# Layer-2 layernorm transposes within the last aggregation block: step schedule and the hand-over of the shared PSUM banks

A Trainium2 kernel in raw Bass, reviewed for correctness before it was run.

## The reference

~~~python
import numpy as np
import jax
import jax.numpy as jnp
def _softmax(x, axis=-1):
    return jax.nn.softmax(x, axis=axis)
def _gelu(x):
    return jax.nn.gelu(x, approximate=True)
def _silu(x):
    return jax.nn.silu(x)
def _sigmoid(x):
    return jax.nn.sigmoid(x)
def _layernorm(x, axis=-1, eps=1e-5):
    m = jnp.mean(x, axis=axis, keepdims=True)
    v = jnp.var(x, axis=axis, keepdims=True)
    return (x - m) / jnp.sqrt(v + eps)
def _scatter_add(tgt, idx, src, axis=0):
    return tgt.at[idx].add(src)
def _segment_sum(src, seg, n):
    return jax.ops.segment_sum(src, seg, n)
kernel_name = 'mk_adj_preln_d2_adj_512_ac8174'
def setup_inputs(seed: int = 0):
    np.random.seed(seed)
    _w = jnp.asarray
    def _rec_inputs():
        import jax
        import jax.numpy as jnp
        _gk = jax.random.key(seed)
        x = -0.0002928 + 1 * jax.random.normal(jax.random.fold_in(_gk, 1), (3327, 512), jnp.float32)
        _a = jax.random.bernoulli(jax.random.fold_in(_gk, 2), 0.00961827, (3327, 3327))
        _a = jnp.logical_or(_a, jnp.eye(3327, dtype=bool))
        _af = _a.astype(jnp.float32)
        adj = _af
        return x, adj
    x, adj = _rec_inputs()
    def _L0_gnn_setup():
        import jax, jax.numpy as jnp
        import numpy as np
        N = 8192
        F_IN = 512
        F_OUT = 512
        DENSITY = 0.01
        key = jax.random.key(seed)
        k_x, k_adj, k_w, k_b = jax.random.split(key, 4)
        input_features = jax.random.normal(k_x, (N, F_IN), dtype=jnp.float32)
        adj = (jax.random.uniform(k_adj, (N, N)) < DENSITY).astype(jnp.float32)
        idx = jnp.arange(N)
        adj = adj.at[idx, idx].set(1.0)
        W = jax.random.normal(k_w, (F_IN, F_OUT), dtype=jnp.float32) / np.sqrt(F_IN)
        b = jax.random.normal(k_b, (F_OUT,), dtype=jnp.float32) * 0.01
        return {'input_features': input_features, 'adj': adj, 'W': W, 'b': b}
    _L0_gnn_all = _L0_gnn_setup()
    _L0_gnn_in = {k: v for k, v in _L0_gnn_all.items() if k in ('W', 'b', )}
    del _L0_gnn_all
    def _L1_gnn_setup():
        import jax, jax.numpy as jnp
        import numpy as np
        N_HEADS = 4
        N_HIDDEN = 512
        SLOPE = 0.01
        NEG = -1000000000.0
        key = jax.random.key(seed)
        k1, k2, k3, k4 = jax.random.split(key, 4)
        N, F_IN = (8192, 512)
        h = jax.random.normal(k1, (N, F_IN), dtype=jnp.float32)
        W = jax.random.normal(k2, (F_IN, N_HIDDEN * N_HEADS), dtype=jnp.float32) * 0.05
        a = jax.random.normal(k3, (N_HEADS, 2 * N_HIDDEN, 1), dtype=jnp.float32) * 0.05
        adj_mat = jnp.where(jax.random.uniform(k4, (N, N)) < 0.01, 0.0, NEG).astype(jnp.float32)
        return {'h': h, 'adj_mat': adj_mat, 'W': W, 'a': a}
    _L1_gnn_all = _L1_gnn_setup()
    _L1_gnn_in = {k: v for k, v in _L1_gnn_all.items() if k in ('W', 'a', )}
    del _L1_gnn_all
    return {
        "x": x,
        "adj": adj,
        "L0_gnn_W": _L0_gnn_in["W"],
        "L0_gnn_b": _L0_gnn_in["b"],
        "L1_gnn_W": _L1_gnn_in["W"],
        "L1_gnn_a": _L1_gnn_in["a"],
    }
def reference(x, adj, L0_gnn_W, L0_gnn_b, L1_gnn_W, L1_gnn_a):
    import jax
    import jax.numpy as jnp
    def _L0_gnn_ref(input_features, adj, W, b):
        import jax, jax.numpy as jnp
        import numpy as np
        N = 8192
        F_IN = 512
        F_OUT = 512
        DENSITY = 0.01
        A = (adj != 0).astype(input_features.dtype)
        hidden = input_features @ W + b
        deg = jnp.sum(A, axis=0)
        return A @ hidden / deg[:, None]
    def _L1_gnn_ref(h, adj_mat, W, a):
        import jax, jax.numpy as jnp
        import numpy as np
        N_HEADS = 4
        N_HIDDEN = 512
        SLOPE = 0.01
        NEG = -1000000000.0
        N = h.shape[0]
        ht = (h @ W).reshape(N, N_HEADS, N_HIDDEN).transpose(1, 0, 2)
        a_src = a[:, :N_HIDDEN, 0]
        a_dst = a[:, N_HIDDEN:, 0]
        src = jnp.einsum('hnd,hd->hn', ht, a_src)
        dst = jnp.einsum('hnd,hd->hn', ht, a_dst)
        e = jax.nn.leaky_relu(src[:, :, None] + dst[:, None, :], SLOPE) + adj_mat[None]
        att = jax.nn.softmax(e, axis=-1)
        h_prime = jnp.einsum('hij,hjd->hid', att, ht)
        return h_prime.mean(axis=0)
    h = jnp.maximum(_layernorm(x, axis=-1), 0.0)
    x = x + _L0_gnn_ref(h, adj, L0_gnn_W, L0_gnn_b)
    h = jnp.maximum(_layernorm(x, axis=-1), 0.0)
    x = x + _L1_gnn_ref(h, adj, L1_gnn_W, L1_gnn_a)
    return x
_drawn_inputs = setup_inputs
def setup_inputs(seed=0):
    import zlib
    import numpy as np
    out = dict(_drawn_inputs(seed))
    spreads = {}
    factors = {'L0_gnn_b': 6.089, 'L1_gnn_a': 5.031}
    for name, (base, spread) in spreads.items():
        noise = np.random.default_rng([zlib.crc32(name.encode()), seed]).standard_normal(out[name].shape)
        drawn = base * np.exp(spread * noise) if base else spread * noise
        out[name] = jnp.asarray(drawn.astype(out[name].dtype))
    for name, factor in factors.items():
        out[name] = (out[name] * factor).astype(out[name].dtype)
    return out
~~~

## The kernel before

This version failed with a data race:

~~~text
PsumBankConflict: PSUM bank conflict (core 0): Activation READ(o_ps) and the earlier PE WRITE(o_ps) both use PSUM bank 4, partitions 0-31, and nothing orders them: the earlier instruction is PE instruction #1611 and engine Activation is only synchronized with PE instructions through #1575. Two engines may not access one 2048-byte PSUM bank within the same 32-partition quadrant at the same time, reads included and whether or not their bytes overlap (here partitions 0-127 on PE and 0-127 on Activation): the bank is one single-ported RAM per partition and the hardware does not arbitrate. On trn2 the NEFF runs to completion and NRT reports TRAINIUM_NC_ERROR_TYPE_PSUM_COLLISION (NRT_EXEC_COMPLETED_WITH_ERR, code 1004), a colliding read can return corrupted data and a colliding Activation or DVE write is mostly dropped; measured for every pairing of a PE write, an Activation read or write and a DVE read or write in one block, clean across quadrants and across banks. Order the two with a semaphore wait, or put them on different banks. (neuron-cc's scheduler fences such pairs, in a pass concourse does not run; Tile serializes the accesses to each PSUM bank.)
Prior Instruction I-12066 :  PE Matmult out=[dt.float16@o_ps_set+896:[[3072, 128], [1, 128]]] in=[dt.float16@ao_reg_set+7952:[[8192, 128], [1, 128]], dt.float16@h_reg_set+896:[[26624, 128], [1, 128]]] start_tensor_calc=True stop_tensor_calc=True is_transpose=True tile_size=(128, 128) tile_position=(0, 0)  update:S[tr_ps]++1
[cut]
~~~

Parts that the change does not touch are left out, as marked.

~~~python
import math
from contextlib import ExitStack
import concourse.bass as bass
from concourse import mybir
F32 = mybir.dt.float32
F16 = mybir.dt.float16
ALU = mybir.AluOpType
ACT = mybir.ActivationFunctionType
AX_X = mybir.AxisListType.X
RMAX = bass.bass_isa.ReduceOp.max
N = 3327
P = 128
NT = (N + P - 1) // P
NP = NT * P
LASTP = N - (NT - 1) * P
LAST16 = LASTP - LASTP % 16
D = 512
KT = D // P
H = 4
PAIRS = NT // 2
BW = 512
NB = (NP + BW - 1) // BW
FULL = NP // BW
LASTW = NP - FULL * BW
IT = BW // P
EPS = 1e-5
SLOPE = 0.01
HS = 2.0 ** 11
PS = 2.0 ** 15
ZS = 2.0 ** -27
WS = 2.0 ** 15
SH = 2.0 ** -17
COEF0 = 1.0 / (SH * HS * WS)
RS = 2.0 ** -5
COEF = RS / (ZS * HS * WS * H)
TINY = 1e-30
ADJ_RING = 4
A_RING = 11
A_MORE = 4
A_GROW = 58
ROW_SLOT = 10
T_RING = 3
HL_RING = 3
def width(b):
    return BW if not isinstance(b, int) or b < FULL else LASTW
def gnn_kernel(nc, x, adjT, W0, b0, W1, a1, out):
    x1_dram = nc.dram_tensor("x1_dram", (NP, D), F32, kind="Internal").ap()
    max_dram = nc.dram_tensor("max_dram", (NP,), F32, kind="Internal").ap()
    c_dram = nc.dram_tensor("c_dram", (H, NP), F32, kind="Internal").ap()
# ... lines 50 to 52 left out
    with ExitStack() as ctx:
        def sb(name, size, dt):
            return ctx.enter_context(nc.sbuf_tensor(name, [P, size], dt))
        def sem(name):
            return ctx.enter_context(nc.semaphore(name))
# ... lines 58 to 133 left out
        w0coef = sb("w0coef", 1, F32)
        degp = sb("degp", NT * NB, F32)
        deg = sb("deg", NT, F32)
        rdeg = sb("rdeg", NT, F32)
# ... lines 138 to 159 left out
        wa3 = wa[:].rearrange("p (k r) -> p k r", k=KT)
        degp3 = degp[:].rearrange("p (t b) -> p t b", b=NB)
        dn3 = dn.rearrange("p (h t) -> p h t", h=H)
        qq3 = qq.rearrange("p (h t) -> p h t", h=H)
# ... lines 164 to 167 left out
        z_ps = ctx.enter_context(nc.psum_tensor("z_ps", [P, KT, 512], F32))
        o_ps = ctx.enter_context(nc.psum_tensor("o_ps", [P, 3, 512], F32))
        c_ps = ctx.enter_context(nc.psum_tensor("c_ps", [P, 512], F32))
# ... lines 171 to 191 left out
            link(dve, nc.vector.tensor_tensor(y1[:, c], y0[:, c], y0[:, c], ALU.mult))
            link(dve, nc.vector.tensor_tensor(y1[:, c], y1[:, c], ve[:, c], ALU.mult))
            link(dve, nc.vector.tensor_scalar(y1[:, c], y1[:, c], -0.5, 1.5, ALU.mult, ALU.add))
            link(dve, nc.vector.scalar_tensor_tensor(out=rs[:, c], in0=y1[:, c], scalar=HS, in1=y0[:, c],
                                                     op0=ALU.mult, op1=ALU.mult))
            nc.vector.scalar_tensor_tensor(out=nb[:, c], in0=mv3[:, c, 0], scalar=-1.0, in1=rs[:, c],
                                           op0=ALU.mult, op1=ALU.mult).then_inc(s_ln, 1)
        def ln_sqrt(act, t0, t1, group):
            act.wait_ge(s_var, group + 1)
            nc.scalar.activation(sd[:, t0:t1], ve[:, t0:t1], ACT.Sqrt).then_inc(s_sqrt, 1)
        order = [FULL] + list(range(FULL))
        NA = NB * PAIRS
        LAST0 = NA - PAIRS
        groups0 = [(0, 2), (2, 4), (4, 8), (8, 14), (14, 20), (20, NT)]
        BIAS_PE = 12
        L0 = order[-1] * IT
        groups1 = [(t, t + IT) for t in range(0, L0, IT)] + [(FULL * IT, NT), (L0, L0 + 2),
                                                             (L0 + 2, L0 + 3), (L0 + 3, L0 + 4)]
        groups_mx = [(t, min(t + IT, NT)) for t in range(0, NT, IT)]
        tiles1 = [t for t0, t1 in groups1 for t in range(t0, t1)]
        pairs1 = [t // 2 for t in tiles1[::2]]
        NG0, NG1 = len(groups0), len(groups1)
        EARLY = 4
        def stats_at(t):
            return 2 + (t - 4) // 2 if t < 20 else t - 10
        def group_at(c):
            return stats_at(groups0[c][1] - 1)
        def tiles_of(c):
            return sum(t1 - t0 for t0, t1 in groups1[:c])
        def o_count(n):
            return sum(width(b) // P for b in order[:n])
        a_slot, a_prev, ring = [], [], [(r, None) for r in range(A_RING)]
        for g in range(NA):
            if g == A_GROW:
                ring = [(A_RING + r, None) for r in range(A_MORE)] + ring
            if g == LAST0:
                ring = [(r, q) for r, q in ring if r != ROW_SLOT]
            slot, prev = ring.pop(0)
            ring.append((slot, g))
            a_slot.append(slot)
            a_prev.append(prev)
        def acc0(n, it):
            if n % 2 == 0:
                return z_ps[:, it]
            return o_ps[:, it] if it < 3 else c_ps[:]
        x_in = [sem(f"x_in{c}") for c in range(NG0)]
        w0_in = [sem(f"w0_in{k}") for k in range(KT)]
        b0_in = sem("b0_in")
        s_const = sem("s_const")
        s_ident0 = sem("s_ident0")
        s_bst = sem("s_bst")
        s_mv = sem("s_mv")
        h0_relu = sem("h0_relu")
        s_w0mx = sem("s_w0mx")
        s_lib = sem("s_lib")
        s_w0red = sem("s_w0red")
        s_b0hi = sem("s_b0hi")
        s_b0lo = sem("s_b0lo")
        w0b_ps = sem("w0b_ps")
        s_w0sc = sem("s_w0sc")
        s_w0hi = sem("s_w0hi")
        s_w0lo = sem("s_w0lo")
        tp_ps = sem("tp_ps")
        ht_hi = sem("ht_hi")
        ht_lo = sem("ht_lo")
        hid_ps = sem("hid_ps")
        hid_sum = sem("hid_sum")
        hid_hi = sem("hid_hi")
        hid_lo = sem("hid_lo")
        adj_in = [sem(f"adj_in{s}") for s in range(ADJ_RING)]
        adj_done = sem("adj_done")
        mx_fold = sem("mx_fold")
        a_ready = sem("a_ready")
        a_pe = sem("a_pe")
        a_act = sem("a_act")
        o_ready = sem("o_ready")
        o_sb = sem("o_sb")
        w_in = [sem(f"w_in{k}") for k in range(KT)]
        wr_in = [sem(f"wr_in{k}") for k in range(KT)]
        a_in = sem("a_in")
        s_wred = sem("s_wred")
        s_wmx = sem("s_wmx")
        s_wmax = sem("s_wmax")
        s_wsc = sem("s_wsc")
        w_hi = sem("w_hi")
        w_lo = sem("w_lo")
        xr_in = [sem(f"xr_in{s}") for s in range(ADJ_RING)]
        xe_in = [sem(f"xe_in{j}") for j in range(EARLY)]
        xe_out = [sem(f"xe_out{j}") for j in range(EARLY)]
        late_in = sem("late_in")
        s_i16 = sem("s_i16")
        s_wa16 = sem("s_wa16")
        s_sdc = sem("s_sdc")
        x1_ready = sem("x1_ready")
        x1_bst = sem("x1_bst")
        s_mv1 = sem("s_mv1")
        x1_out = [sem(f"x1_out{s}") for s in range(ADJ_RING)]
        mt_ps = sem("mt_ps")
        mt_red = sem("mt_red")
        st1_ready = sem("st1_ready")
        st1_split = sem("st1_split")
        hi1_done = sem("hi1_done")
        tr_ps = sem("tr_ps")
        tr_sb = sem("tr_sb")
        sd_ps = sem("sd_ps")
        mr_ps = sem("mr_ps")
        mr_sb = sem("mr_sb")
        mr_out = sem("mr_out")
        s_dmx = sem("s_dmx")
        s_dall = sem("s_dall")
        s_dn = sem("s_dn")
        s_vv = sem("s_vv")
        s_vvp = sem("s_vvp")
        s_vmask = sem("s_vmask")
        cb_ps = sem("cb_ps")
        c0_sb = sem("c0_sb")
        f_hi = sem("f_hi")
        f_lo = sem("f_lo")
        s_carg = sem("s_carg")
        s_cexp = sem("s_cexp")
        cr_ps = sem("cr_ps")
        cr_sb = sem("cr_sb")
        cr_out = sem("cr_out")
        c_in = [sem(f"c_in{h}") for h in range(H)]
        e_in = [sem(f"e_in{p}") for p in range(PAIRS)]
        mb_in = sem("mb_in")
        x1_in = sem("x1_in")
        def load_c(sp, b, h):
            W = width(b)
            sp.dma_start(c_bc[:, h, 0:W], c_dram[h, bass.ds(b * BW, W)].partition_broadcast(P)
                         ).then_inc(c_in[h], 16)
        def load_max(sp, b):
            W = width(b)
            sp.dma_start(max_bc[:, 0:W], max_dram[bass.ds(b * BW, W)].partition_broadcast(P)).then_inc(mb_in, 16)
        def load_e(sp, b, p):
            W = width(b)
            sp.dma_start(e_blk[:, bass.ds(p * 2, 2), 0:W],
                         adj_t[:, bass.ds(p * 2, 2), bass.ds(b * BW, W)]).then_inc(e_in[p], 16)
        def load_x1(sp, b):
            n = width(b) // P
            sp.dma_start(out_acc[:, 0:n], x1_t[:, bass.ds(b * IT, n), :]).then_inc(x1_in, 16)
        LOAD0 = PAIRS + 3
        CHUNK0 = PAIRS + 6
        RELOAD0 = CHUNK0 + 2 * KT * H + 4
        SPLIT_STEP = 4
        LN1_AT = [3 + 2 * m for m in range(NT - 1)]
        LATE_SPLIT = PAIRS - IT // 2
        EARLY_N = 4
        early_max = [FULL, 0, 1, 2]
        late_max = [3, 4, 5]
        LATE_MAX_AT = [4, 10, 16]
        MR_AT = 28
        MAX_PE = EARLY_N * PAIRS + 5
        MAX_DVE = MAX_PE + A_RING + A_MORE + 2
        SUM_G = LAST0 + 2
        BACK_G = SUM_G + 8
        def unit(i):
            return i // 2 if i < NT - 2 else PAIRS - 1 + i - (NT - 2)
        out_st = sem("out_st")
        e_here = sem("e_here")
        e_sub = sem("e_sub")
        e_ready = sem("e_ready")
        t1_ready = sem("t1_ready")
        p_ready = sem("p_ready")
        acc_done = sem("acc_done")
        hi_ready = sem("hi_ready")
        lo_ready = sem("lo_ready")
        hl_free = sem("hl_free")
        z_bank = sem("z_bank")
        z_hi = sem("z_hi")
        z_lo = sem("z_lo")
        acc_sum = sem("acc_sum")
        acc_hi = sem("acc_hi")
        acc_lo = sem("acc_lo")
        rs_ps = sem("rs_ps")
        rs_sb = sem("rs_sb")
        rinv_done = sem("rinv_done")
        o_done = sem("o_done")
        o_out = sem("o_out")
        LOOP0, LOOP1 = 5, PAIRS - 2
        E_PRE = LOOP0 + 2
        E_PRE0 = 3
        E_LATE = PAIRS - LOOP1
        assert LOOP1 - LOOP0 + (LOOP1 - LOOP0 + 1) == PAIRS
        def seg_next(b, h):
            return (b, h + 1) if h < H - 1 else ((b + 1, 0) if not isinstance(b, int) or b < FULL else None)
        def o_before(b, h):
            if isinstance(b, int) and b == FULL:
                return FULL * H * IT + h * (LASTW // P)
            return (b * H + h) * IT
        def e_of(b, h, p):
            looped = not isinstance(p, int)
            if h == 0 and isinstance(b, int) and b == 0:
                return (b, p + E_PRE - LOOP0) if looped else None
            if h == 0:
                return (b, p + E_LATE) if looped or p == LOOP0 - 1 else None
            if h == H - 1 and (not isinstance(b, int) or b < FULL):
                return (b + 1, p - LOOP0) if looped else None
            return None
        def blocks(eng, body, first=0):
            for b in range(first):
                body(b)
            with eng.Fori(first, FULL - 1) as b:
                body(b)
            body(FULL - 1)
            body(FULL)
        def exp_e(act, b, p):
            W = width(b)
            act.wait_ge(e_sub, b * NT + p * 2 + 2)
            e = e_blk[:, bass.ds(p * 2, 2), 0:W]
            nc.scalar.activation(e, e, ACT.Exp).then_inc(e_ready, 1)
        def subtract_max(dve, b, p):
            W = width(b)
            if isinstance(b, int) and b == 0 and isinstance(p, int):
                dve.wait_ge(e_in[p], 16)
                dve.wait_ge(mb_in, 16)
            else:
                dve.wait_ge(e_here, b * PAIRS + p + 1)
            for u in range(2):
                e = e_blk[:, p * 2 + u, 0:W]
                nc.vector.tensor_tensor(e, e, max_bc[:, 0:W], ALU.subtract).then_inc(e_sub, 1)
        def layer2_sync(sp):
            def store(b):
                sp.wait_ge(o_out, (b + 1) * H * IT + 2 if not isinstance(b, int) or b < FULL
                           else FULL * H * IT + H * LASTW // P + 1)
                if isinstance(b, int) and b == FULL:
                    r0, r1 = FULL * BW, FULL * BW + P
                    sp.dma_start(out[r0:r1, :], out_acc[:, 0]).then_inc(out_st, 16)
                    sp.wait_ge(o_out, FULL * H * IT + H * LASTW // P + 2)
                    sp.dma_start(out[r1:r1 + LAST16, :], out_acc[0:LAST16, 1]).then_inc(out_st, 16)
                    sp.dma_start(out[r1 + LAST16:N, :], out_acc[LAST16:LASTP, 1]).then_inc(out_st, 16)
                else:
                    sp.dma_start(out[bass.ds(b * BW, BW), :].rearrange("(t p) d -> p t d", p=P),
                                 out_acc[:, 0:IT]).then_inc(out_st, 16)
            def body(b):
                if not isinstance(b, int) or b < FULL:
                    nxt = b + 1
                    for h in range(H - 1):
                        sp.wait_ge(p_ready, (b * H + h + 1) * NT)
                        load_c(sp, nxt, h)
                    sp.wait_ge(e_sub, (b + 1) * NT)
                    load_max(sp, nxt)
                    for p in range(PAIRS):
                        sp.wait_ge(p_ready, (b * H + H - 1) * NT + 2 * p + 2)
                        load_e(sp, nxt, p)
                    sp.wait_ge(p_ready, (b + 1) * H * NT)
                    load_c(sp, nxt, H - 1)
                store(b)
                if not isinstance(b, int) or b < FULL:
                    sp.wait_ge(out_st, (b + 1) * 16)
                    load_x1(sp, nxt)
                else:
                    sp.wait_ge(out_st, (FULL + 3) * 16)
            blocks(sp, body)
        def layer2_gpsimd(pool):
            def pairs_here(b, p0, p1):
                for p in range(p0, p1):
                    pool.wait_ge(e_in[p], (b + 1) * 16)
                    pool.wait_ge(mb_in, (b + 1) * 16)
                    pool.sem_inc(e_here, 1)
            def add_halves(b, h):
                W = width(b)
                pool.wait_ge(acc_done, (b * H + h + 1) * PAIRS + T_RING)
                nc.gpsimd.tensor_tensor(p_acc[:, h % 2, 0, 0:W], p_acc[:, h % 2, 0, 0:W], p_acc[:, h % 2, 1, 0:W],
                                        ALU.add).then_inc(acc_sum, 1)
            pairs_here(0, 0, PAIRS)
            def body(b):
                for h in range(H - 1):
                    add_halves(b, h)
                more = not isinstance(b, int) or b < FULL
                if more:
                    pairs_here(b + 1, 0, LOOP1 - LOOP0)
                add_halves(b, H - 1)
                if more:
                    pairs_here(b + 1, LOOP1 - LOOP0, PAIRS)
            blocks(pool, body)
        def layer2_scalar(act, c_first, c_rows, high1_one):
            def t1(b, h, p):
                W = width(b)
                g = (b * H + h) * PAIRS + p
                row = c_bc[:, h, 0:W]
                if isinstance(b, int) and b == 0 and h == 0 and isinstance(p, int):
                    if p == 0:
                        act.wait_ge(cb_ps, 1)
                        act.wait_ge(s_vvp, 2)
                        row = o_ps[:, 1]
                    elif p == 1:
                        act.wait_ge(c0_sb, 1)
                elif isinstance(p, int) and p == 0:
                    act.wait_ge(c_in[h], (b + (h > 0)) * 16)
                act.wait_ge(acc_done, g + 1)
# ... lines 483 to 486 left out
            def step(b, h, p, after=None):
                W = width(b)
# ... lines 489 to 498 left out
            def evacuate(b, h):
                W = width(b)
# ... lines 501 to 544 left out
        def layer2_vector(dve, split1_one):
            def lo_part(b, h, p):
                W = width(b)
# ... lines 548 to 551 left out
            def accumulate(b, h, p):
                W = width(b)
# ... lines 554 to 563 left out
            def step(b, h, p, before=None, lone=False):
                W = width(b)
# ... lines 566 to 583 left out
            def evacuate_z(b, h):
                W = width(b)
# ... lines 586 to 663 left out
        def layer2_tensor(pe):
            def pair(b, h, p, first=False, last=False, before=None):
                W = width(b)
# ... lines 667 to 692 left out
            def project(b, h):
                W = width(b)
# ... lines 695 to 734 left out
        with nc.Block() as block:
            @block.sync
            def _(sp):
# ... lines 738 to 740 left out
                def load_adj(g):
                    n, p = divmod(g, PAIRS)
                    W = width(order[n])
# ... lines 744 to 869 left out
            def _(dve):
                def awork(g):
                    n, p = divmod(g, PAIRS)
                    b, s = order[n], g % ADJ_RING
                    W = width(b)
# ... lines 875 to 1058 left out
                def x1_tile(i):
# ... lines 1060 to 1066 left out
                    if 0 <= it < IT:
                        if it < IT - 1:
                            dve.wait_ge(o_ready, (IT - 1) * (NB - 2) + 1 + it + 1)
                        else:
                            dve.wait_ge(a_pe, NA)
                        o = acc0(NB - 1, it)
                    else:
                        dve.wait_ge(o_sb, o_count(order.index(t // IT)) + t % IT + 1)
                        o = xs[:, t]
                    nc.vector.scalar_tensor_tensor(out=x1_place(i), in0=o, scalar=rdeg[:, t:t + 1],
# ... lines 1077 to 1184 left out
            def _(act):
# ... lines 1186 to 1207 left out
                def degrees(g):
                    n, p = divmod(g, PAIRS)
                    W = width(order[n])
# ... lines 1211 to 1217 left out
                def evacuate(n):
# ... lines 1219 to 1221 left out
                    for it in range(last + 1):
                        if it < last:
                            act.wait_ge(o_ready, before + it + 1)
                        else:
                            act.wait_ge(a_pe, (n + 1) * PAIRS)
                        nc.scalar.activation(xs[:, b * IT + it], acc0(n, it), ACT.Copy).then_inc(o_sb, 1)
                def w1_high(k):
                    act.wait_ge(wr_in[k], 16)
# ... lines 1230 to 1266 left out
                def high1(j):
                    t = tiles1[2 * j]
                    act.wait_ge(st1_ready, 2 * j + 2)
                    if t == L0:
                        act.wait_ge(mt_ps, NB)
                    h = late_h[:, 0:2] if t == L0 else h16[:, t:t + 2]
                    nc.scalar.activation(h[:, :, 0], ln1_stage[:, j % 2], ACT.Copy).then_inc(hi1_done, 1)
# ... lines 1274 to 1291 left out
                def transposed1(i):
                    act.wait_ge(tr_ps, i + 1)
                    if i == 0:
                        act.wait_ge(mx_fold, NB)
                    if i >= 2:
                        act.wait_ge(sd_ps, i - 1)
# ... lines 1298 to 1302 left out
                                             ACT.Copy).then_inc(tr_sb, 1)
                def max_rows():
                    act.wait_ge(mr_ps, 1)
                    nc.scalar.activation(max_st[0:NT], o_ps[0:NT, 2, 0:P], ACT.Copy).then_inc(mr_sb, 1)
                def high1_one(u):
                    act.wait_ge(st1_ready, NT - 1 + u)
                    if u == 1:
                        act.wait_ge(a_pe, NA)
                    h = late_h[:, 2] if u == 0 else h16[:, tiles1[NT - 1]]
                    nc.scalar.activation(h[:, 0], ln1_stage[:, (PAIRS - 1) % 2, u], ACT.Copy).then_inc(hi1_done, 1)
                def relus1(c):
                    act.wait_ge(s_ln, NG0 + c + 1)
                def next_sqrt(c):
                    ln_sqrt(act, *groups1[c + 1], NG0 + c + 1)
                relu1(4)
                relu1(5)
                high1(2)
                transposed1(0)
                relu1(6)
                relu1(7)
                transposed1(1)
                high1(3)
                next_sqrt(1)
                transposed1(2)
                back = 3
                for c in range(2, 5):
                    relus1(c)
                    for j in (2 * c, 2 * c + 1):
                        relu1(2 * j)
                        transposed1(back)
                        relu1(2 * j + 1)
                        high1(j)
                        if j == 2 * c + 1:
                            next_sqrt(c)
                        transposed1(back + 1)
                        back += 2
                for c in (5, 6):
                    i0 = tiles_of(c)
                    relus1(c)
                    relu1(i0)
                    transposed1(back)
                    relu1(i0 + 1)
                    high1(i0 // 2)
                    next_sqrt(c)
                    transposed1(back + 1)
                    back += 2
                    if c == 5:
                        max_rows()
                transposed1(back)
                relus1(7)
                relu1(NT - 2)
                high1_one(0)
                for i in range(back + 1, NT - 1):
                    transposed1(i)
                next_sqrt(7)
                relus1(8)
                relu1(NT - 1)
                transposed1(NT - 1)
                exp_e(act, 0, 0)
                act.wait_ge(s_dn, 1)
                for q in range(2):
                    nc.scalar.activation(ev4[:, q], dn3, ACT.Exp, scale=wacoef[:, q:q + 1]).then_inc(s_vv, 1)
                act.wait_ge(s_carg, 1)
                nc.scalar.activation(cc3, cc3, ACT.Exp, scale=wacoef[:, 0:1]).then_inc(s_cexp, 1)
                exp_e(act, 0, 1)
                def c_first():
                    act.wait_ge(x1_out[0], 16 * sum((NA + i) % ADJ_RING == 0 for i in range(PAIRS - EARLY)))
                    nc.scalar.activation(c_bc[:, 0], o_ps[:, 1], ACT.Copy).then_inc(c0_sb, 1)
                def c_rows():
                    act.wait_ge(mr_out, 16)
                    act.wait_ge(cr_ps, 1)
                    nc.scalar.activation(c_st[0:H * NT], o_ps[0:H * NT, 0, 0:P], ACT.Copy).then_inc(cr_sb, 1)
                layer2_scalar(act, c_first, c_rows, high1_one)
            @block.tensor
            def _(pe):
                def transpose0(t):
                    pe.wait_ge(h0_relu, t + 1)
                    if t >= 2:
                        pe.wait_ge(ht_lo, t - 1)
                    for k in range(KT):
                        mm = nc.tensor.transpose(o_ps[:, t % 2, k * P:(k + 1) * P], xs[:, t, k * P:(k + 1) * P],
                                                 ident[:])
                    mm.then_inc(tp_ps, 1)
                def hidden(t):
                    pe.wait_ge(ht_lo, t + 1)
                    if 2 <= t < BIAS_PE + 2:
                        pe.wait_ge(hid_lo, t - 1)
                    elif t >= BIAS_PE + 2:
                        pe.wait_ge(hid_sum, t - 1 - BIAS_PE)
                    bank = o_ps[:, 2] if t % 2 == 0 else c_ps[:]
                    for k in range(KT):
                        if t == 0:
                            pe.wait_ge(s_w0lo, k + 1)
                        for m, (hs, ws) in enumerate(((0, 0), (0, 1), (1, 0))):
                            mm = nc.tensor.matmul(bank, ht0[:, t % 3, hs, k], w0_16[:, ws, k],
                                                  start=k == 0 and m == 0,
                                                  stop=t >= BIAS_PE and k == KT - 1 and m == 2)
                    if t < BIAS_PE:
                        if t == 0:
                            pe.wait_ge(s_b0lo, 1)
                        mm = nc.tensor.matmul(bank, b0_one, b0_16, start=False, stop=True)
                    mm.then_inc(hid_ps, 1)
                pe.wait_ge(s_const, 6)
                transpose0(0)
                transpose0(1)
                pe.wait_ge(s_w0mx, 1)
                nc.tensor.matmul(z_ps[:, 0, 0:1], ones_m, w0mx[:], start=True, stop=True).then_inc(w0b_ps, 1)
                hidden(0)
                transpose0(2)
                hidden(1)
                transpose0(3)
                for t in range(4, NT + 2):
                    hidden(t - 2)
                    if t < NT:
                        transpose0(t)
                def pair(g):
                    n, p = divmod(g, PAIRS)
                    its = width(order[n]) // P
                    pe.wait_ge(a_ready, g + 1)
                    if n == 0:
                        pe.wait_ge(hid_lo, 2 * p + 2)
                    if n >= 2 and p == 0:
                        pe.wait_ge(o_sb, o_count(n - 1))
                    a = a_ring[a_slot[g]]
                    for it in range(its):
                        for u in range(2):
                            for s in range(2):
                                mm = nc.tensor.matmul(acc0(n, it), a[:, u, it * P:(it + 1) * P],
                                                      hid16[:, 2 * p + u, s], start=p == 0 and u == 0 and s == 0,
                                                      stop=p == PAIRS - 1 and u == 1 and s == 1)
                        if it == its - 1:
                            mm.then_inc(a_pe, 1)
                        elif p == PAIRS - 1:
                            mm.then_inc(o_ready, 1)
                def transpose_max(c, bank):
                    t0, t1 = groups_mx[c]
                    for t in range(t0, t1):
                        mm = nc.tensor.transpose(bank[:, (t - t0) * P:(t - t0 + 1) * P],
                                                 adj_max[:, t * P:(t + 1) * P], ident[:])
                    mm.then_inc(mt_ps, 1)
                def max_rows():
                    pe.wait_ge(mt_red, NB)
                    nc.tensor.transpose(o_ps[0:NT, 2, 0:P], rows_mx[:], ident[:]).then_inc(mr_ps, 1)
                def transpose1(i):
                    t = tiles1[i]
                    if i >= 2:
                        pe.wait_ge(tr_sb, i - 1)
                    if i < NT - 1:
                        pe.wait_ge(st1_split, unit(i) + 1)
                        pe.wait_ge(s_i16, 1)
                        h = late_h[:, t - L0] if L0 <= t < L0 + 3 else h16[:, t]
                        for s in range(2):
                            for k in range(KT):
                                mm = nc.tensor.transpose(o16[:, i % 2, (s * KT + k) * P:(s * KT + k + 1) * P],
                                                         h[:, s, k * P:(k + 1) * P], ident16)
                    else:
                        pe.wait_ge(st1_ready, i + 1)
                        for k in range(KT):
                            mm = nc.tensor.transpose(o_ps[:, i % 2, k * P:(k + 1) * P],
                                                     ln1_stage[:, (i // 2) % 2, i % 2, k * P:(k + 1) * P], ident[:])
                    mm.then_inc(tr_ps, 1)
                def scores(i):
                    t = tiles1[i]
                    pe.wait_ge(tr_sb, i + 1)
                    pe.wait_ge(s_wa16, 1)
                    for k in range(KT):
                        if i < NT - 1:
                            for s in range(2):
                                mm = nc.tensor.matmul(c_ps[:, t * 4 * H:(t + 1) * 4 * H], ht1_16[:, i % 2, s, k],
                                                      wa16[:, k].rearrange("p s r -> p (s r)"),
                                                      start=k == 0 and s == 0, stop=k == KT - 1 and s == 1)
                        else:
                            mm = nc.tensor.matmul(c_ps[:, t * 4 * H:t * 4 * H + 2 * H], ht1[:, i % 2, k], wa3[:, k],
                                                  start=k == 0, stop=k == KT - 1)
                    mm.then_inc(sd_ps, 1)
                for g in range(LAST0):
                    if g == (EARLY_N + 1) * PAIRS:
                        pe.wait_ge(mt_red, len(early_max))
                    pair(g)
                    if g == MAX_PE:
                        pe.wait_ge(mx_fold, EARLY_N)
                        pe.wait_ge(o_sb, o_count(EARLY_N))
                    if 0 <= g - MAX_PE < len(early_max):
                        transpose_max(early_max[g - MAX_PE], acc0(1, g - MAX_PE))
                def late_step(it, p):
                    g = LAST0 + p
                    pe.wait_ge(a_ready, g + 1)
                    a = a_ring[a_slot[g]]
                    for u in range(2):
                        for s in range(2):
                            mm = nc.tensor.matmul(acc0(NB - 1, it), a[:, u, it * P:(it + 1) * P],
                                                  hid16[:, 2 * p + u, s], start=p == 0 and u == 0 and s == 0,
                                                  stop=p == PAIRS - 1 and u == 1 and s == 1)
                    if it == IT - 1:
                        mm.then_inc(a_pe, 1)
                    elif p == PAIRS - 1:
                        mm.then_inc(o_ready, 1)
                pe.wait_ge(o_sb, o_count(NB - 2))
                for step in range(IT * PAIRS):
                    late_step(*divmod(step, PAIRS))
                    for c, at in zip(late_max, LATE_MAX_AT):
                        if step == at:
                            pe.wait_ge(o_sb, o_count(NB - 1))
                            pe.wait_ge(mx_fold, NB)
                            if c != late_max[0]:
                                pe.wait_ge(mt_red, len(early_max) + late_max.index(c))
                            transpose_max(c, o_ps[:, 2])
                    if step == MR_AT:
                        max_rows()
                    for i in range(NT - 1):
                        if step == LN1_AT[i]:
                            transpose1(i)
                            if i > 0:
                                scores(i - 1)
                def keep_clock(n):
                    for i in range(n):
                        nc.tensor.matmul(o_ps[:, 2], h16[:, 0, 0, 0:P], h16[:, 0, 0], start=True, stop=True)
                scores(NT - 2)
                pe.wait_ge(mr_sb, 1)
                pe.wait_ge(st1_split, 1)
                keep_clock(15)
                transpose1(NT - 1)
                keep_clock(2)
                scores(NT - 1)
                keep_clock(9)
                pe.wait_ge(s_cexp, 1)
                pe.wait_ge(tr_sb, NT)
                for t in range(IT):
                    mm = nc.tensor.transpose(o_ps[:, 1, t * P:(t + 1) * P], rows_c[:, t:t + 1].broadcast_to((P, P)),
                                             ident[:])
                mm.then_inc(cb_ps, 1)
                nc.tensor.transpose(o_ps[0:H * NT, 0, 0:P], rows_c[:], ident[:]).then_inc(cr_ps, 1)
                keep_clock(11)
                layer2_tensor(pe)
def kernel(x, adj, L0_gnn_W, L0_gnn_b, L1_gnn_W, L1_gnn_a):
    import numpy as np
    import concourse.bacc as bacc
    from concourse.bass_utils import run_bass_kernel_spmd
    x, adj = np.asarray(x), np.asarray(adj)
    adjT = adj.T
    adjT = np.concatenate([adjT, adjT[:, N - 1:]], axis=1)
    adjT = np.ascontiguousarray(np.concatenate([adjT, adjT[N - 1:]], axis=0))
    arrays = {
        "x_in": np.ascontiguousarray(np.concatenate([x, x[N - 1:]], axis=0)),
        "adjT_in": adjT,
        "W0_in": np.ascontiguousarray(L0_gnn_W),
        "b0_in": np.ascontiguousarray(L0_gnn_b),
        "W1_in": np.ascontiguousarray(L1_gnn_W),
        "a1_in": np.ascontiguousarray(L1_gnn_a),
    }
    nc = bacc.Bacc("TRN2", target_bir_lowering=False, num_devices=1)
    args = [nc.dram_tensor(name, a.shape, mybir.dt.from_np(a.dtype), kind="ExternalInput").ap()
            for name, a in arrays.items()]
    out = nc.dram_tensor("out_dram", (N, D), F32, kind="ExternalOutput").ap()
    gnn_kernel(nc, *args, out)
    result = run_bass_kernel_spmd(nc, [arrays], core_ids=[0])
    return result.results[0]["out_dram"]
~~~

## The change

While TensorE accumulates the last block of the first layer in `z_ps`, it also transposes the layer-2 layernorm tiles into `o_ps` and projects them into `c_ps`. The previous block's results still lie in those banks until ScalarE has copied them out. The change starts the transposes at step 5, packs 25 of them at a pitch of about 1.9 steps into the 52 steps, and makes the first one wait until the previous block has been evacuated.

~~~diff
--- before.py
+++ after.py
@@ -333,9 +333,9 @@
         LOAD0 = PAIRS + 3
         CHUNK0 = PAIRS + 6
         RELOAD0 = CHUNK0 + 2 * KT * H + 4
         SPLIT_STEP = 4
-        LN1_AT = [3 + 2 * m for m in range(NT - 1)]
+        LN1_AT = [math.ceil(5 + 1.9 * m) for m in range(NT - 1)]
         LATE_SPLIT = PAIRS - IT // 2
         EARLY_N = 4
         early_max = [FULL, 0, 1, 2]
         late_max = [3, 4, 5]
@@ -1444,8 +1444,10 @@
                     pe.wait_ge(mt_red, NB)
                     nc.tensor.transpose(o_ps[0:NT, 2, 0:P], rows_mx[:], ident[:]).then_inc(mr_ps, 1)
                 def transpose1(i):
                     t = tiles1[i]
+                    if i == 0:
+                        pe.wait_ge(o_sb, o_count(NB - 1))
                     if i >= 2:
                         pe.wait_ge(tr_sb, i - 1)
                     if i < NT - 1:
                         pe.wait_ge(st1_split, unit(i) + 1)
~~~

## The check

The check is the build for the chip, then a run in the instruction-level simulator with its race detector on. The run must end, and the outputs must be finite and agree with the reference within bounds. The ways it can end:

A. it passes
B. a data race: two accesses to the same memory (SBUF, PSUM or DRAM) that nothing orders, a PSUM bank conflict among them
C. a semaphore race: a wait that different increments can meet, or an increment or clear that is not ordered with a wait and can change what the wait sees
D. deadlock or hang: instructions wait on each other for ever, whether the build finds the cycle, the simulator stops, or the run times out
E. NaN or inf turns up in an output or on the way
F. wrong values: finite, but they differ from the reference by more than the check allows
G. a read of memory that was never written or still holds another tile's data, or an access out of bounds
H. the build refuses the kernel: no space, an operand or instruction that the hardware rules do not allow, or a check of the builder such as low-precision accumulation
I. the chip stops the program with an error

## The review, before the run

**The reported conflict.** `NT = 26`, `NB = 7`, `PAIRS = 13`, and `order = [6,0,1,2,3,4,5]`. Block n = 5 is odd, so `acc0` puts it in `o_ps[:, 0..2]` and `c_ps`, which are banks 4 to 7. The last block, n = 6, goes to `z_ps`.

ScalarE's `evacuate(5)` reads `it = 0` after an `o_ready` increment. From that matmul, 12 more finish `pair(77)`, 16 make late steps 0 to 3, and 8 are `transpose1(0)`. The sum is 36, and 1575 + 36 = 1611. So the reported pair is `transpose1(0)` at step 3 against the evacuation of bank 4. The old PE stream waited for that evacuation only at step 4.

**Does the wait cover it?** `o_count(6) = 2 + 5*4 = 22`. Each evacuating activation ends in `.then_inc(o_sb, 1)`, so 22 means all four reads of n = 5 have completed. `pe.wait_ge(o_sb, o_count(NB - 1))` therefore orders banks 4, 5, 6 and 7. `transpose1(1)`, which has no `tr_sb` wait, and `scores(0)` into `c_ps` follow it in PE order. The wait at step 4 already gives the same order, so the new one is a second guard.

**Schedule.** `ceil(5 + 1.9*m)` for m = 0..24 gives 5, 7, 9, 11, 13, 15, 17, 19, 21, 23, 24, 26, 28, ..., 42, 43, 45, 47, 49, 51. All are distinct and at most 51, and there are 52 steps, so every transpose is issued. Rounding is harmless: 1.9*10 and 1.9*20 round to 19.0 and 38.0. `math` is imported. `scores(i - 1)` still trails by one, and `scores(NT - 2)` follows the loop.

**Other banks.**
- Banks 4 and 5: `pe.wait_ge(tr_sb, i - 1)` holds transpose i until ScalarE has read transpose i-2. Safe.
- Bank 6: each later `transpose_max` waits on `mt_red`, `max_rows` waits for all seven reductions, and `keep_clock` waits on `mr_sb`. Safe.
- `ht1_16`: `transposed1(i)` waits `sd_ps >= i - 1`, and `scores(i - 2)` shares a step with `transpose1(i - 1)`. Safe.
- `z_ps`: `x1_tile` waits for 17, 18 and 19 of `o_ready`, reached at steps 12, 25 and 38, then for `a_pe`. These precede the transposes that need them, at steps 47, 49 and 51 and after the loop. Safe.

**Deadlock over `o_sb`.** `transposed1` is defined and first called after the ScalarE code that holds the evacuations. `evacuate(5)` needs only `o_ready` and `a_pe >= 78`, which come from `pair(77)`. The wait closes no cycle.

**Deadlock over `mt_red`, least trusted.** The maximum transposes stay at steps 4, 10 and 16, but fewer layernorm transposes now precede the last two. At step 10 PE waits for `mt_red >= 5` with transposes 0 to 2 issued, where the old order had 0 to 3.

ScalarE runs `high1(4)` after `transposed1(3)`. If VectorE placed split 4 before the first late reduction, PE would wait for ever. The VectorE order is in the omitted lines. Split 4 is not needed before transpose 8, at step 21, while the reduction's input is ready from step 4, so such an order is unlikely.

At step 16, and at step 28 where `max_rows` now precedes transpose 12, the dropped transpose unlocks only `relu1(12)` or `relu1(18)` before ScalarE's next `transposed1`. The matching `high1` comes later still. ScalarE's own `max_rows` follows `transposed1(16)`, so it closes no cycle.

**Implicit ordering.** Against the accumulation steps, every transpose moves later or stays, so `tr_ps` now implies more finished PE work. A consumer using `o_ready` as proof of an earlier transpose could lose its order. None is visible; `high1` for tile 20 uses `mt_ps >= 7` explicitly.

**Semaphores and numerics.** `o_sb` has one incrementing engine and only rises. Operands, dtypes, shapes and `start`/`stop` flags are unchanged. What remains is a fault past the old stopping point in code not shown.

A 0.73, B 0.10, C 0.02, D 0.09, E 0.01, F 0.03, G 0.01, H 0.005, I 0.005

Forecast: A

## The result

The version failed with a data race.

~~~text
RaceCondition: Single-core race (core 0)
WRITE(rs) without proper synchronization with prior op READ(rs) which is Activation instruction #306, but this WRITE is only synchronized with Activation instructions through #299.
Prior Instruction I-6938 : ACT Activation wait:S[xe_out2]>=16 out=[dt.float32@z_reg_set:[[2048, 128], [1, 512]]] in=[dt.float32@z_reg_set:[[2048, 128], [1, 512]], dt.float32@nb_set+4:[[26, 128], [1, 1]], dt.float32@rs_set+4:[[26, 128], [1, 1]], 0] func=ActivationFunctionType.Relu  update:S[st1_ready]++1
Current Instruction I-1856 : DVE TensorScalarPtr wait:S[dve_step]>=87 out=[dt.float32@rs_set+4:[[26, 128], [1, 4]]] in=[dt.float32@y1_set+4:[[26, 128], [1, 4]], 2048, dt.float32@y0_set+4:[[26, 128], [1, 4]]] op0=AluOpType.mult reverse0=False op1=AluOpType.mult reverse1=False apply_transpose=False is_tensor_scalar_addr=False is_scalar_tensor_tensor=True is_tensor_tensor_scan=False negate_second_output=False  update:S[dve_step]++1
~~~

## The repair

A later version passed the same check. Against the failing version:

~~~diff
--- before.py
+++ after.py
@@ -1308,18 +1308,19 @@
                     act.wait_ge(st1_ready, NT - 1 + u)
                     if u == 1:
                         act.wait_ge(a_pe, NA)
                     h = late_h[:, 2] if u == 0 else h16[:, tiles1[NT - 1]]
                     nc.scalar.activation(h[:, 0], ln1_stage[:, (PAIRS - 1) % 2, u], ACT.Copy).then_inc(hi1_done, 1)
                 def relus1(c):
                     act.wait_ge(s_ln, NG0 + c + 1)
                 def next_sqrt(c):
                     ln_sqrt(act, *groups1[c + 1], NG0 + c + 1)
+                relus1(1)
                 relu1(4)
                 relu1(5)
                 high1(2)
                 transposed1(0)
                 relu1(6)
                 relu1(7)
                 transposed1(1)
                 high1(3)
                 next_sqrt(1)
@@ -1461,18 +1462,20 @@
                         pe.wait_ge(st1_ready, i + 1)
                         for k in range(KT):
                             mm = nc.tensor.transpose(o_ps[:, i % 2, k * P:(k + 1) * P],
                                                      ln1_stage[:, (i // 2) % 2, i % 2, k * P:(k + 1) * P], ident[:])
                     mm.then_inc(tr_ps, 1)
                 def scores(i):
                     t = tiles1[i]
                     pe.wait_ge(tr_sb, i + 1)
                     pe.wait_ge(s_wa16, 1)
+                    if i == NT - 1:
+                        pe.wait_ge(s_sdc, 4)
                     for k in range(KT):
                         if i < NT - 1:
                             for s in range(2):
                                 mm = nc.tensor.matmul(c_ps[:, t * 4 * H:(t + 1) * 4 * H], ht1_16[:, i % 2, s, k],
                                                       wa16[:, k].rearrange("p s r -> p (s r)"),
                                                       start=k == 0 and s == 0, stop=k == KT - 1 and s == 1)
                         else:
                             mm = nc.tensor.matmul(c_ps[:, t * 4 * H:t * 4 * H + 2 * H], ht1[:, i % 2, k], wa3[:, k],
                                                   start=k == 0, stop=k == KT - 1)
~~~

## Which parts matter

Each of these was run through the same check:

- only the part of the repair at lines 1317 to 1317 (from `relu1(4)`) of the failing version: failed with a data race ("PsumBankConflict: PSUM bank conflict (core 0): PE WRITE(c_ps) and the earlier DVE READ(c_ps) both use PSUM bank 7, partitions 0-31, and nothing orders them: the earlier instruction is DVE instruction #650 and engine PE is only synchronized with DVE instructions through #646. Two engines may not access one 2048-byte PSUM bank within the same 32-partition quadrant at the same time, reads included and whether or not their bytes overlap (here partitions 0-127 on DVE and 0-127 on PE): the bank is one single-ported RAM per partition and the hardware does not a")
- only the part of the repair at lines 1470 to 1470 (from `for k in range(KT):`) of the failing version: failed with a data race, as before

## Why

**The lines.** The fault is in ScalarE's layer-2 sequence, which the change does not touch. `relus1(c)` is the wait `act.wait_ge(s_ln, NG0 + c + 1)`. It holds ScalarE until VectorE has written `rs` and `nb` for group c, because the `nb` instruction that follows the write of `rs` ends in `.then_inc(s_ln, 1)`.

`groups1` has nine groups, c = 0 to 8. After the definition, `relus1` is called for c = 2, 3, 4, then 5 and 6, then 7 and 8. Group 1 is `(4, 8)`, that is `relu1(4)` to `relu1(7)`. Those four calls come straight after the definitions, and no `relus1(1)` stands before them.

**How the message arises.** The prior instruction is a Relu with per-partition operands `rs_set+4` and `nb_set+4`, which increments `st1_ready`. Since `tiles1[4]` is 4, it is `relu1(4)`. The wait printed on it is `S[xe_out2]>=16`, a DMA semaphore, which says nothing of `rs`.

The current instruction writes four columns from `rs_set+4`. Its operator pair and its factor 2048 (`HS`) match `link(dve, nc.vector.scalar_tensor_tensor(out=rs[:, c], ...))` for columns 4 to 7. VectorE is ordered behind ScalarE only through #299, while the Relu is #306.

Nothing orders the two in either direction. The message has the read as the earlier access, so the Relu ran before the statistics it needed. The offset in `NG0 + c + 1` shows one `s_ln` serving both layernorms, and `rs` has 26 columns, one per tile. The value it found was therefore most likely the first layernorm's.

**The repair.** The added `relus1(1)` makes ScalarE wait for `s_ln >= 6 + 1 + 1 = 8` before `relu1(4)`. The write then comes before the read, and the in-order calls `relu1(5)` to `relu1(7)` are covered too. This is a cure, since it puts the intended value in place before the read. Run alone, it removes the `rs` report, and the run then stops at a second fault, on other memory.

That second fault is a PSUM conflict on bank 7 between a PE write and an earlier VectorE read of `c_ps`. `scores` waits only on `tr_sb` and `s_wa16`. ScalarE raises `tr_sb`, and the wait on `s_wa16` is for 1 in every call, so neither is seen to release the bank from VectorE's reads. The added `pe.wait_ge(s_sdc, 4)` stands before `scores(NT - 1)`. Run alone, it leaves the failure as before, because it does not touch `rs`. Both parts are needed; together they passed.

**What has nothing to do with it.** The new `LN1_AT` and the `o_sb` wait in `transpose1` do not order ScalarE against VectorE over `rs`. The repair keeps both, and the passing run shows no further conflict on bank 4.

**Not settled.** The missing `relus1(1)` was already in the earlier version, which stopped at the bank conflict first. Whether that version would have shown this race with only that conflict removed was not run. The increments of `s_sdc` and the VectorE reads of `c_ps` are in lines left out, so why the number is 4 cannot be checked. Whether the new step schedule brought the `c_ps` conflict about or it was there before was not run either.

## On a chip

Yes. The Trainium skill's page "Trainium Architecture — The Big Picture" says engines run in parallel and are ordered only by semaphores, so ScalarE could scale tile 4, and perhaps tiles 5 to 7, with stale `rs` and `nb` and give wrong values, depending on timing. The `c_ps` conflict found behind it is of the same kind as the bank 4 conflict of the version before, whose fuller message says that trn2 reports a PSUM collision (code 1004) and that a colliding read can return corrupted data.

## The review in hindsight

The review closed with "What remains is a fault past the old stopping point in code not shown." That took the shown ScalarE sequence as sound, and the review records no check of its `relus1` waits. But the version before had stopped at the bank conflict, so no run above had vouched for what came after it.

The review walked this very sequence for deadlocks ("ScalarE runs `high1(4)` after `transposed1(3)`") and never asked what each `relu1` waits for. Listing the arguments of `relus1` would have shown it: 2 to 8 are called, `groups1` has nine groups, and `relu1(4)` to `relu1(7)` belong to group 1. The body of `relu1` and the calls for group 0 are left out, so this gave a strong suspicion rather than proof. It still deserved far more than 0.10 on B.

The review ordered `scores(0)` into `c_ps` after block 5's evacuation, but its list of other banks leaves bank 7 out. It did not ask who reads the scores there, although no wait in `scores` is seen to follow a VectorE read of the bank. The readers themselves are in lines left out.

The arithmetic on the reported conflict, `o_count(6) = 22`, the step list and the conclusion that the new wait orders banks 4 to 7 after block 5's evacuation are consistent with the runs. No deadlock appeared.

## What to carry to other kernels

When a version failed early, a fix for that one message proves nothing about the code behind the stopping point; review that code as if it were new. Where a helper waits once per group, list its arguments against the groups and look for the missing number. For statistics kept in a buffer used by two layers, find the semaphore that orders the second layer's reads after the second write, and the one that orders that write after the first layer's reads. For a PSUM bank that collects small results, check every writer against readers of the bank's other columns too.
